# A change to a kernel

A Trainium2 kernel in raw Bass. Each change is traced through the code before it is run; then its result is given, and at the end why.

## The inputs

From the reference program:

~~~python
kernel_name = 'mk_adj_resnorm_d4_adj_r2_1c5449'
~~~

The reference program's inputs, by name, type and shape:

~~~text
x: float32 [64, 128, 256]
adj: float32 [64, 128, 128]
nodemask: bool [64, 128]
L0_gnn_W: float32 [256, 512]
L1_gnn_Wq_w: float32 [256, 256]
L1_gnn_Wq_b: float32 [256]
L1_gnn_Wk_w: float32 [256, 256]
L1_gnn_Wk_b: float32 [256]
L1_gnn_Wv_w: float32 [256, 256]
L1_gnn_Wv_b: float32 [256]
L2_gnn_W_qkv: float32 [256, 1536]
L2_gnn_W_out: float32 [512, 256]
L2_gnn_b_out: float32 [256]
L3_gnn_Wv: float32 [256, 256]
L3_gnn_bv: float32 [256]
L3_gnn_aw: float32 [512, 1]
L3_gnn_ab: float32 [1]
L3_gnn_Wk: float32 [3, 256, 256]
L3_gnn_bk: float32 [3, 256]
~~~

## The kernel

This version passes the check below. Parts that the changes do not touch are left out, as marked.

~~~python
from contextlib import ExitStack
import numpy as np
import concourse.bass as bass
from concourse import mybir
F32 = mybir.dt.float32
F32R = mybir.dt.float32r
U8 = mybir.dt.uint8
ALU = mybir.AluOpType
ACT = mybir.ActivationFunctionType
AX = mybir.AxisListType
N = 128
D = 256
C = D // 128
G = 2
# ... lines 15 to 18 left out
EPS_DEG, EPS_LN, EPS_ROW = 1e-6, 1e-5, 1e-12
BIG = float(np.finfo(np.float32).max)
SLOPE = 0.2
# ... lines 22 to 28 left out
eT01 PV0 ohi0 olo0 S1 E10 T10 x11 T11 eT11 PV1 ohi1 out1 hH1 hH2 hRs hN kXT kXhi kXlo ks y20 kyhi0 kylo0 Ty0 k1hi0 k1lo0 TT0 y21
kylo1 Ty1 k1hi1 k1lo1 kdg ksj kz kE kW kNm kT kThi kTlo kH1 kH2 yN""".split()
INNER_DONE = """mDeg mRdeg mSum mBn mRv aDen aRec aRden aBn aRsv gRow gM2 hR00 hR01 hR10 hR11 hBn hRsv kSc kSp kSl kDen kSum kBn kRsv kRsr""".split()
SETUP = "ident in_m in_p in_q in_a in_h in_k weights_mm weights_ev weights_hi weights_lo weights_pool gate edge_pe edge_act edge_dve edge_pool".split()
EDGE = {
    ("mW0", 1): 1, ("mA0", 1): 2, ("mW0", 2): 3, ("mA0", 2): 4, ("aG", 1): 5, ("aV", 1): 6, ("aV", 2): 7, ("aG", 2): 8,
    ("mA0", 3): 9, ("q0", 1): 10, ("aG", 3): 11, ("mW0", 4): 12, ("q0", 2): 13, ("mW0", 5): 14, ("v0", 2): 15,
# ... lines 36 to 43 stand in the diff
def build(nc, x, xt, adj, adjt, mask, maskT, wm, wq, wk, wvT, bv, columns, wqkv, wout, bout, wkvT, kab, wk3, bk3_rows, out):
    pairs = x.shape[0] // G
    with ExitStack() as ctx:
        def sb(name, *shape, dt=F32):
            return ctx.enter_context(nc.sbuf_tensor(name, [128, *shape], dt))
        S = {n: ctx.enter_context(nc.semaphore(n)) for n in DONE + INNER_DONE + SETUP}
# ... lines 50 to 59 left out
        ident, ones = sb("identity", 128), sb("ones", 2 * G)
        minus_half, minus_one, eps_ln = sb("minus_half", G), sb("minus_one", G), sb("eps_ln", G)
# ... lines 62 to 70 left out
        bk3_bc = sb("bk3_bc", D)
        x0, x1, x1b, x2, x2b, x3 = (sb(n, G, D) for n in "x0 x1 x1b x2 x2b x3".split())
        hh = {s: sb("h_" + s, G, D) for s in "mahk"}
        stats = {s: sb("stats_" + s, G, 6) for s in "mahk"}
        mv = {s: sb("mv_" + s, G, 2) for s in "mahk"}
        ve = {s: sb("ve_" + s, G) for s in "mahk"}
        rstd = {s: sb("rstd_" + s, G) for s in "mahk"}
        shift = {s: sb("shift_" + s, G) for s in "mahk"}
        xT = {s: parts("xT_" + s, C, G * N) for s in "mahk"}
        x0T, x1T = sb("x0T", C, G * N), sb("x1T", C, G * N)
        adj0T, adj1T, adj2, adj3 = (sb(n, G, N) for n in "adj0T adj1T adj2 adj3".split())
# ... lines 82 to 96 left out
        kT = work[:, 1024:2048].rearrange("p (m n) -> p m n", m=4)
# ... lines 98 to 101 left out
        ky2, ks, ks5 = parts("ky2", G, D), sb("ks", G, 2), sb("ks5", G)
        ky1 = parts("ky1", G, D)
        kl, kl5, kz, kw, kt = (sb(n, G, N) for n in "kl kl5 kz kw kt".split())
        kT_ = parts("kT_", G, N)
        kdg, ksp, ksl = parts("kdg", G, N), (sb("ksp", G, dt=F32R),), sb("ksl", G)
        ones_r = sb("ones_r", 128, dt=F32R)
        kden, krden = sb("kden", G), sb("krden", G)
        ksum = sb("ksum", G, D)
# ... lines 110 to 121 left out
        og = out.rearrange("(p g) n f -> p n g f", g=G)
# ... lines 123 to 126 left out
        def bank_of(product):
            return bank[BANK[product]]
        def as_f32(t):
            return t.bitcast(F32)
# ... lines 131 to 136 left out
        def _(sp):
            def load(signal, dst, src):
                sp.dma_start(dst, src).then_inc(S[signal], 16)
            def gate():
                sp.sem_inc(S["gate"], 1)
# ... lines 142 to 145 left out
            def before(op, p, step=1):
                if not isinstance(p, int) or p > 0:
                    sp.wait_ge(S[op], step * p)
# ... lines 149 to 168 left out
            def do_Lx0T(p):
                before("mXlo", p)
                gate()
                sp.dma_start(x0T[:].rearrange("p c n -> p (c n)"), xt[p]).then_inc(S["Lx0T"], 16)
            def do_LadjT0(p):
                before("mAlo", p)
                gate()
                sp.dma_start(adj0T[:].rearrange("p g n -> p (g n)"), adjt[p]).then_inc(S["LadjT0"], 16)
            def do_Lx0(p):
                before("mH2", p)
                gate()
                sp.dma_start(x0[:], xg[p]).then_inc(S["Lx0"], 16)
            def do_LadjT1(p):
                before("aP", p)
                gate()
                sp.dma_start(adj1T[:].rearrange("p g n -> p (g n)"), adjt[p]).then_inc(S["LadjT1"], 16)
            def do_Lmask(p):
                before("gM", p)
                gate()
                sp.dma_start(mrow8[:], mrowg[p].unsqueeze(0).broadcast_to([128, G * N]).rearrange("q (g n) -> q g n", g=G)).then_inc(S["Lmask"], 16)
                sp.dma_start(mcol8[:], mcolg[p]).then_inc(S["Lmask"], 16)
            def do_Ladj2(p):
                before("exs", p)
                gate()
                sp.dma_start(adj2[:].rearrange("p g n -> p (g n)"), adj[p]).then_inc(S["Ladj2"], 16)
            def do_Ladj3(p):
# ... lines 195 to 200 stand in the diff
                sp.dma_start(og[p], y[:]).then_inc(S["Sy"], 16)
            do_Lx0T(0); dWm(); dWp(); do_Ladj2(0); do_Ladj3(0); do_Lmask(0); do_Lx0T(1); do_LadjT0(0); do_Lx0(0); dWq(); dWa()
            do_LadjT0(1); do_LadjT1(0); dWh(); do_Lx0(1); do_Lx0T(2); dWk(); do_LadjT0(2); do_Lmask(1); do_Ladj2(1); do_Lx0T(3)
            do_Lx0(2); do_LadjT0(3); do_LadjT1(1); do_LadjT1(2); do_LadjT0(4); do_Lx0T(4); do_Lx0(3); do_Lx0T(5); do_LadjT0(5)
            do_Lx0(4); do_LadjT1(3); do_Ladj2(2); do_Ladj3(1); do_Lx0(5); do_Lmask(2); do_Lx0T(6); do_LadjT1(4); do_LadjT0(6)
            do_Ladj2(3); do_Lx0T(7); do_Ladj3(2); do_Lmask(3); do_Sy(0); do_Ladj2(4); do_LadjT1(5); do_Lx0(6); do_Lmask(4)
            do_LadjT0(7)
            with sp.Fori(8, pairs) as t:
                do_Lx0T(t); do_LadjT1(t - 2); do_Lx0(t - 1); do_Ladj3(t - 5); do_Lmask(t - 3); do_Sy(t - 7); do_LadjT0(t)
# ... lines 210 to 217 stand in the diff
                if edge:
                    instruction.then_inc(S["edge_pool"], 1)
            def gate():
                pool.sem_inc(S["gate"], 1)
            def before(op, n, step=1):
                if not isinstance(n, int) or n > 1:
                    pool.wait_ge(S[op], step * (n - 1))
            def ident_setup():
                pool.memset(ident[:], 0.0).then_inc(S["ident"], 1)
# ... lines 227 to 229 left out
                pool.memset(ones[:], 1.0).then_inc(S["ident"], 1)
                pool.wait_ge(S["ident"], 1)
                pool.affine_select(out=ident[:], in_=ident[:], compare_op=ALU.not_equal, fill=1.0, base=0,
                                   pattern=[[-1, 128]], channel_multiplier=1).then_inc(S["ident"], 1)
                pool.wait_ge(S["ident"], 3)
# ... lines 235 to 278 left out
            def do_x2b(n):
                pool.tensor_tensor(x2b[:], x2[:], bout_bc[:].unsqueeze(1).broadcast_to([128, G, D]), ALU.add).then_inc(S["x2b"], 1)
# ... lines 281 to 293 left out
            def do_exs(n):
                pool.wait_ge(S["ex"], n)
                pool.tensor_tensor(exs[:], ex[:], adj2[:], ALU.add).then_inc(S["exs"], 1)
            def do_mix(n):
                pool.wait_ge(S["exs"], n)
                pool.tensor_tensor(mix[:], exs[:], m2[:], ALU.mult).then_inc(S["mix"], 1)
            def do_hRs(n):
                pool.wait_ge(S["hH2"], n)
                pool.tensor_tensor(ve["h"][:], mv["h"][:, :, 1], eps_ln[:], ALU.add).then_inc(S["hRsv"], 1)
                pool.wait_ge(S["hRsv"], n)
                pool.tensor_tensor(rstd["h"][:], ve["h"][:], minus_half[:], ALU.pow).then_inc(S["hRs"], 1)
            def do_kdg(n):
                pool.wait_ge(S["ks"], n)
                pool.tensor_tensor(ksp[0][:], ks[:, :, 1], ones[:, 0:G], ALU.mult).then_inc(S["kSp"], 1)
                pool.tensor_tensor(kdg[0][:], ident[:].unsqueeze(1).broadcast_to([128, G, N]), ks[:, :, 1:2].broadcast_to([128, G, N]), ALU.mult)
                pool.wait_ge(S["kSp"], n)
                pool.tensor_tensor(ksl[:], ks[:, :, 1], as_f32(ksp[0][:]), ALU.subtract).then_inc(S["kSl"], 1)
                pool.wait_ge(S["kSl"], n)
                pool.tensor_tensor(kdg[1][:], ident[:].unsqueeze(1).broadcast_to([128, G, N]), ksl[:].unsqueeze(2).broadcast_to([128, G, N]), ALU.mult).then_inc(S["kdg"], 1)
            def do_kRs(n, edge=False):
                pool.wait_ge(S["kH2"], n)
                pool.tensor_tensor(shift["k"][:], mv["k"][:, :, 0], minus_one[:], ALU.mult)
                pool.tensor_tensor(ve["k"][:], mv["k"][:, :, 1], eps_ln[:], ALU.add).then_inc(S["kRsv"], 1)
                pool.wait_ge(S["kRsv"], n)
# ... lines 318 to 323 stand in the diff
            loW(); do_aP(2); do_mix(1); pool.wait_ge(S["in_h"], 16 * LOADS["h"]); do_x2b(1); do_mR(3); do_aPlo(2); do_mXlo(4)
            loH(); pool.wait_ge(S["edge_dve"], EDGE["aH2", 2]); do_aRs(2, edge=True); do_mAlo(4); do_aP(3); do_x1b(3); do_mR(4)
            do_mXlo(5); do_aPlo(3); do_mAlo(5); do_gM(2); do_exs(2); do_mix(2); do_hRs(1)
            pool.wait_ge(S["edge_dve"], EDGE["aH2", 3]); do_aRs(3); do_x2b(2); do_kdg(1); do_x1b(4); do_aP(4); do_mR(5)
            do_aPlo(4); do_exs(3); do_gM(3); do_mXlo(6); do_hRs(2); do_kRs(1); do_mAlo(6); pool.wait_ge(S["mN"], 5); do_x1b(5)
            pool.wait_ge(S["gM"], 3); do_mix(3)
            with pool.Fori(6, pairs) as t:
                do_aRs(t - 2); do_x2b(t - 3); do_kdg(t - 4); do_mXlo(t + 1); do_aP(t - 1); do_mR(t); do_aPlo(t - 1); do_gM(t - 2)
                do_x1b(t); do_hRs(t - 3); do_mAlo(t + 1); do_exs(t - 2); do_mix(t - 2); do_kRs(t - 4)
# ... lines 333 to 339 stand in the diff
                if edge:
                    instruction.then_inc(S["edge_pe"], 1)
            def product3(o, lhs, rhs, first=True, last=True, skip=False):
                pe.matmul(o, lhs[0], rhs[0], start=first, stop=False, skip_group_check=skip)
                pe.matmul(o, lhs[0], rhs[1], start=False, stop=False, skip_group_check=skip)
# ... lines 345 to 347 left out
            def before(op, n, step=1):
                if not isinstance(n, int) or n > 1:
                    pe.wait_ge(S[op], step * (n - 1))
            def pA():
                pe.wait_ge(S["ident"], 3)
# ... lines 353 to 381 left out
            def warm(name, count):
                for _ in range(count):
                    pe.matmul(bank_of(name)[:], Wm[0][:, 0, 0:128], Wm[0][:, 0], start=True, stop=True)
            def transposes(name, src):
                b = bank_of(name).rearrange("p (c g n) -> p c g n", c=C, g=G)
                for c in range(C):
                    for g in range(G):
                        mm = pe.transpose(b[:, c, g], src[:, g, c * 128:(c + 1) * 128], ident[:])
                return mm
# ... lines 391 to 441 left out
            def hop(g, columns, features):
                return product3(bank_of(f"y01{g}")[:, columns], part(kT_, every, g), part(features, every, g), first=False, skip=True)
# ... lines 444 to 506 left out
            def do_PV0(n):
                pe.wait_ge(S["eT00"], n)
                heads_values(0).then_inc(S["PV0"], 1)
            def do_out0(n):
                heads_out(0)
            def do_S1(n):
                heads_scores(1).then_inc(S["S1"], 1)
            def do_T10(n):
                heads_transpose(1, 0).then_inc(S["T10"], 1)
            def do_T11(n):
                heads_transpose(1, 1).then_inc(S["T11"], 1)
            def do_PV1(n):
                pe.wait_ge(S["eT11"], n)
# ... lines 520 to 528 stand in the diff
                hops_zero_one(0)
            def do_Ty0(n):
                hop(0, slice(D, 2 * D), ky2).then_inc(S["Ty0"], 1)
            def do_TT0(n):
                pe.wait_ge(S["k1lo0"], n)
                hop(0, slice(0, D), ky1).then_inc(S["TT0"], 1)
            def do_y21(n):
                pe.wait_ge(S["kXlo"], n)
                hop_two(1).then_inc(S["y21"], 1)
            def do_y011(n):
                hops_zero_one(1)
            def do_Ty1(n):
                pe.wait_ge(S["kTlo"], n)
# ... lines 542 to 548 stand in the diff
                    mm = pe.matmul(bank_of("ksj")[:, g * N:(g + 1) * N], ks[:, g, 1:2].broadcast_to([128, 128]), ident[:], start=True, stop=True)
                mm.then_inc(S["ksj"], 1)
            def do_ksj(n):
                pe.wait_ge(S["kdg"], n)
                for t in range(2):
                    mm = pe.matmul(bank_of("ksj")[:, 0:G * N], ones_r[:], kdg[t][:].rearrange("p g n -> p (g n)"), start=t == 0, stop=t == 1)
                mm.then_inc(S["ksj"], 1)
            def do_kT(n):
                pe.wait_ge(S["kNm"], n)
                for g in range(G):
                    mm = pe.transpose(bank_of("kT")[:, g * N:(g + 1) * N], kt[:, g], ident[:])
                mm.then_inc(S["kT"], 1)
            pRow(); pe.wait_ge(S["weights_lo"], WEIGHT["loM"]); pe.wait_ge(S["mXlo"], 1); do_mW1(1)
            pe.wait_ge(S["weights_lo"], WEIGHT["loM"]); do_mW0(1, edge=True); pA(); pe.wait_ge(S["mAlo"], 1); do_mA1(1)
            do_mA0(1, edge=True); pCol(); pe.wait_ge(S["mH1"], 1); do_mW0(2, edge=True); do_mW1(2); pe.wait_ge(S["ident"], 3)
# ... lines 564 to 570 left out
            pe.wait_ge(S["weights_pool"], WEIGHT["loQ"]); do_q1(1); pe.wait_ge(S["ek1"], 1); warm("aPV0", 5); do_aPV0(2)
# ... lines 572 to 591 left out
            pe.wait_ge(S["olo0"], 2); do_out0(2); do_aPV1(4); pe.wait_ge(S["edge_dve"], EDGE["olo1", 2]); do_out1(2)
            with pe.Fori(5, pairs) as t:
                do_k0(t - 2); do_v1(t - 2); pe.wait_ge(S["hH1"], t - 3); pe.wait_ge(S["kH1"], t - 4); do_S0(t - 2); do_S1(t - 2)
                pe.wait_ge(S["ev1"], t - 2); do_mW0(t + 1); do_aXT(t); do_kXT(t - 3); do_v0(t - 2); pe.wait_ge(S["x11"], t - 2)
                do_mW1(t + 1); do_aG(t); do_mA0(t + 1); do_y21(t - 3); do_y20(t - 3); do_mA1(t + 1); pe.wait_ge(S["aXf"], t)
                do_y011(t - 3); do_aV(t); pe.wait_ge(S["aGT"], t); do_x2T(t - 1); pe.wait_ge(S["mH1"], t + 1); do_T01(t - 2)
                pe.wait_ge(S["kylo0"], t - 3); do_aS(t); pe.wait_ge(S["kylo1"], t - 3); do_y010(t - 3); do_ksj(t - 3)
                pe.wait_ge(S["eT01"], t - 2); do_q1(t - 1); pe.wait_ge(S["aEx"], t); do_T11(t - 2); do_T00(t - 2); do_T10(t - 2)
                pe.wait_ge(S["kz"], t - 3); do_k1(t - 1); do_PV0(t - 2); pe.wait_ge(S["eq1"], t - 1); do_PV1(t - 2); do_kT(t - 3)
                do_q0(t - 1); pe.wait_ge(S["ek1"], t - 1); do_aPV0(t); pe.wait_ge(S["olo0"], t - 2); do_aPV1(t); do_out0(t - 2)
                do_Ty1(t - 3); do_Ty0(t - 3); do_out1(t - 2); do_TT1(t - 3); do_TT0(t - 3)
            do_k0(30); do_v1(30); pe.wait_ge(S["kH1"], 28); do_S0(30); do_S1(30); do_aXT(32); do_kXT(29); do_v0(30); do_aG(32)
            do_y21(29); do_y20(29); pe.wait_ge(S["aXf"], 32); do_y011(29); do_aV(32); pe.wait_ge(S["aGT"], 32); do_x2T(31)
            do_T01(30); pe.wait_ge(S["kylo0"], 29); do_aS(32); pe.wait_ge(S["kylo1"], 29); do_y010(29); do_ksj(29)
            pe.wait_ge(S["eT01"], 30); do_q1(31); pe.wait_ge(S["aEx"], 32); do_T11(30); do_T00(30); do_T10(30)
            pe.wait_ge(S["kz"], 29); do_k1(31); do_PV0(30); do_PV1(30); do_kT(29); do_q0(31); pe.wait_ge(S["ek1"], 31)
            do_aPV0(32); pe.wait_ge(S["olo0"], 30); do_aPV1(32); do_out0(30); do_Ty1(29); do_Ty0(29); do_out1(30); do_TT1(29)
            do_TT0(29); do_k0(31); do_v1(31); pe.wait_ge(S["kH1"], 29); do_S0(31); do_S1(31); do_kXT(30); do_v0(31); do_y21(30)
            do_y20(30); do_y011(30); do_x2T(32); do_T01(31); pe.wait_ge(S["kylo1"], 30); do_y010(30); do_ksj(30)
            pe.wait_ge(S["eT01"], 31); do_q1(32); do_T11(31); do_T00(31); pe.wait_ge(S["edge_act"], EDGE["ev0", 31]); do_T10(31)
            pe.wait_ge(S["kz"], 30); do_k1(32); do_PV0(31); do_PV1(31); do_kT(30); do_q0(32); pe.wait_ge(S["olo0"], 31)
            do_out0(31); do_Ty1(30); do_Ty0(30); do_out1(31); do_TT1(30); do_TT0(30); do_k0(32); do_v1(32)
            pe.wait_ge(S["kH1"], 30); do_S0(32); do_S1(32); pe.wait_ge(S["x01"], 32); warm("kXT", 4); do_kXT(31); do_v0(32)
# ... lines 615 to 623 stand in the diff
            def mark(instruction, edge):
                if edge:
                    instruction.then_inc(S["edge_act"], 1)
            def copy(dst, src):
                return act.activation(dst, src, ACT.Copy)
            def before(op, n, step=1):
                if not isinstance(n, int) or n > 1:
                    act.wait_ge(S[op], step * (n - 1))
            def hiM():
                act.wait_ge(S["in_m"], 16 * LOADS["m"])
                copy(Wm[0][:], wm_in)
                act.wait_ge(S["ident"], 3)
                copy(my[0][:, :, D:D + 2], ones[:].rearrange("p (g n) -> p g n", g=G)).then_inc(S["weights_hi"], 1)
            def hiV():
                act.wait_ge(S["in_a"], 16 * LOADS["a"])
                copy(Wv[0][:], wv_in)
                act.wait_ge(S["ident"], 3)
                copy(av[0][:, :, D:D + 2], ones[:].rearrange("p (g n) -> p g n", g=G)).then_inc(S["weights_hi"], 1)
# ... lines 642 to 758 left out
            def do_kyhi0(n):
                act.wait_ge(S["y20"], n)
                copy(ky2[0][:, 0], bank_of("y20")[:, 0:D]).then_inc(S["kyhi0"], 1)
            def do_k1hi0(n):
                act.wait_ge(S["Ty0"], n)
                copy(ky1[0][:, 0], bank_of("y010")[:, D:2 * D]).then_inc(S["k1hi0"], 1)
            def do_kyhi1(n, edge=False):
                act.wait_ge(S["y21"], n)
                mark(copy(ky2[0][:, 1], bank_of("y21")[:, 0:D]), edge)
            def do_k1hi1(n):
                act.wait_ge(S["Ty1"], n)
                copy(ky1[0][:, 1], bank_of("y011")[:, D:2 * D]).then_inc(S["k1hi1"], 1)
            def do_kz(n):
                act.wait_ge(S["ksj"], n)
                for g in range(G):
                    act.activation(kl[:, g], bank_of("ksj")[:, g * N:(g + 1) * N], ACT.Exp, bias=ks[:, g, 0:1])
                    last = act.activation(kl5[:, g], bank_of("ksj")[:, g * N:(g + 1) * N], ACT.Exp, bias=ks5[:, g:g + 1], scale=SLOPE)
                last.then_inc(S["kz"], 1)
            def do_kNm(n):
                act.wait_ge(S["kW"], n)
                for g in range(G):
                    last = act.activation(kt[:, g], kw[:, g], ACT.Copy, scale=krden[:, g:g + 1])
                last.then_inc(S["kNm"], 1)
            def do_kThi(n):
                act.wait_ge(S["kT"], n)
                copy(kT_[0][:], bank_of("kT")[:, 0:G * N].rearrange("p (g n) -> p g n", g=G)).then_inc(S["kThi"], 1)
            def do_yN(n):
                before("Sy", n, 16)
# ... lines 787 to 792 stand in the diff
            do_mE0(2); do_mE1(2); do_aXhi(1); do_mXhi(3); do_aXf(1); hiQ(); act.wait_ge(S["weights_lo"], WEIGHT["loP"])
            act.wait_ge(S["edge_pe"], EDGE["aG", 1]); do_aGT(1); do_ex(1); hiK(); do_aEx(1)
            act.wait_ge(S["weights_hi"], WEIGHT["hiV"]); act.wait_ge(S["edge_pe"], EDGE["aV", 1]); do_aVhi(1, edge=True)
            do_aPhi(1); act.wait_ge(S["weights_lo"], WEIGHT["loP"]); do_aE(1); do_aXhi(2); do_mE0(3)
            act.wait_ge(S["edge_pe"], EDGE["aV", 2]); do_aVhi(2); do_aXf(2); do_ex(2); act.wait_ge(S["edge_pe"], EDGE["aG", 2])
            do_aGT(2); do_mAhi(3); do_mE1(3); do_mXhi(4); do_hXhi(1); do_aEx(2); hiO(); do_aE(2); hiH(); do_aPhi(2)
            act.wait_ge(S["weights_mm"], WEIGHT["pCol"]); do_ek0(1); act.wait_ge(S["weights_lo"], WEIGHT["loM"])
            act.wait_ge(S["edge_pe"], EDGE["q0", 1]); do_eq0(1); act.wait_ge(S["weights_mm"], WEIGHT["pCol"])
            act.wait_ge(S["k1"], 1); do_ek1(1); act.wait_ge(S["weights_lo"], WEIGHT["loM"]); do_eq1(1); do_aXhi(3); do_aXf(3)
            do_mAhi(4); act.wait_ge(S["weights_lo"], WEIGHT["loV"]); do_ev1(1); do_E01(1, edge=True)
            act.wait_ge(S["edge_dve"], EDGE["x10", 1]); do_E10(1); act.wait_ge(S["edge_pe"], EDGE["aG", 3]); do_aGT(3)
            act.wait_ge(S["edge_pe"], EDGE["mW0", 4]); do_mE0(4); do_mE1(4); act.wait_ge(S["x00"], 1); do_E00(1); do_hXhi(2)
# ... lines 805 to 810 left out
            act.wait_ge(S["edge_pe"], EDGE["q0", 2]); do_eq0(2, edge=True); do_aXhi(4); do_ev1(2); do_E01(2); do_kXhi(1)
            do_aXf(4); do_mE1(5); do_E11(2); act.wait_ge(S["edge_pe"], EDGE["mW0", 5]); do_mE0(5); do_kyhi0(1)
            do_kyhi1(1, edge=True); do_E10(2); do_aGT(4); do_E00(2); act.wait_ge(S["edge_pe"], EDGE["v0", 2]); do_ev0(2)
# ... lines 814 to 816 left out
            do_E11(3); do_mE1(6); act.wait_ge(S["x00"], 3); do_E00(3); do_kyhi1(2); do_aGT(5); do_kyhi0(2); do_E10(3); do_hXhi(4)
            do_eT01(3); do_ev0(3); do_aEx(5); do_mXhi(7); do_aVhi(5); do_kz(2); act.wait_ge(S["T11"], 3); do_eT11(3); do_eT00(3)
            do_eT10(3); do_eq1(4); do_aPhi(5); do_kNm(2); act.wait_ge(S["k1"], 4); do_ek1(4); do_ohi0(3); do_yN(1); do_ohi1(3)
# ... lines 820 to 832 left out
            do_kyhi1(29); do_kyhi0(29); do_aGT(32); do_E00(30); do_hXhi(31); do_eT01(30); do_ev0(30); do_aEx(32); do_aVhi(32)
            do_kz(29); do_eq1(31); do_eT00(30); do_eT10(30); do_eT11(30); do_kNm(29); do_aPhi(32); do_aE(32); do_ohi0(30)
            do_ek1(31); do_ohi1(30); do_kThi(29); do_yN(28); do_k1hi1(29); do_k1hi0(29); do_eq0(31); do_ek0(31); do_ev1(31)
            do_ex(31); do_E01(31); do_kXhi(30); do_E11(31, edge=True); act.wait_ge(S["edge_dve"], EDGE["x10", 31]); do_E10(31)
            do_kyhi1(30); do_kyhi0(30); do_E00(31); do_hXhi(32); do_eT01(31); do_ev0(31, edge=True); do_kz(30); do_eq1(32)
            do_eT00(31); do_eT10(31); do_eT11(31); do_kNm(30); do_ohi0(31); do_ek1(32); do_ohi1(31); do_kThi(30); do_yN(29)
            do_k1hi1(30); do_k1hi0(30); do_eq0(32); do_ek0(32); do_ev1(32); do_ex(32); do_E01(32); do_kXhi(31)
# ... lines 840 to 847 stand in the diff
                if edge:
                    instruction.then_inc(S["edge_dve"], 1)
            def gate():
                dve.sem_inc(S["gate"], 1)
            def before(op, n, step=1):
                if not isinstance(n, int) or n > 1:
                    dve.wait_ge(S[op], step * (n - 1))
# ... lines 855 to 857 left out
            def loM():
                low(Wm, wm_in, every, "hiM")
                low(my, ones[:].rearrange("p (g n) -> p g n", g=G), (every, every, slice(D, D + 2)), "hiM").then_inc(S["weights_lo"], 1)
            def loV():
                low(Wv, wv_in, every, "hiV")
                low(av, ones[:].rearrange("p (g n) -> p g n", g=G), (every, every, slice(D, D + 2)), "hiV").then_inc(S["weights_lo"], 1)
# ... lines 864 to 999 left out
                dve.tensor_tensor(oT[1][:, 0], by_four(bank_of("PV0")), as_f32(oT[0][:, 0]), ALU.subtract).then_inc(S["olo0"], 1)
# ... lines 1001 to 1023 left out
            def do_M11(n, edge=False):
                dve.reciprocal(hr[:, 1, 4:8], hden[:, 1, 4:8]).then_inc(S["hR11"], 1)
# ... lines 1026 to 1030 left out
            def do_olo1(n, edge=False):
                dve.wait_ge(S["ohi1"], n)
                mark(dve.tensor_tensor(oT[1][:, 1], by_four(bank_of("PV1")), as_f32(oT[0][:, 1]), ALU.subtract), edge)
            def do_hH1(n):
                dve.wait_ge(S["out1"], n)
                dve.tensor_tensor(hh["h"][:], bank_of("out")[:].rearrange("p (g n) -> p g n", g=G), x2b[:], ALU.add).then_inc(S["hH1"], 1)
            def do_hH2(n):
                dve.wait_ge(S["hH1"], n)
                for g in range(G):
                    last = dve.bn_stats(stats["h"][:, g], hh["h"][:, g])
                last.then_inc(S["hBn"], 1)
                dve.wait_ge(S["hBn"], n)
                gate()
# ... lines 1044 to 1049 stand in the diff
                for g in range(G):
                    last = dve.tensor_scalar(x3[:, g], hh["h"][:, g], mv["h"][:, g, 0:1], rstd["h"][:, g:g + 1], ALU.subtract, ALU.mult)
                last.then_inc(S["hN"], 1)
            def do_kXlo(n):
                dve.wait_ge(S["kXhi"], n)
                dve.tensor_tensor(xT["k"][1][:], chunks(bank_of("kXT")), as_f32(xT["k"][0][:]), ALU.subtract).then_inc(S["kXlo"], 1)
            def do_ks(n):
                dve.wait_ge(S["kyhi0"], n)
                for g in range(G):
                    last = dve.tensor_tensor(ks[:, g], bank_of(f"y2{g}")[:, D:D + 2], ke2[:], ALU.add)
                last.then_inc(S["kSc"], 1)
                dve.wait_ge(S["kSc"], n)
                dve.tensor_scalar(ks5[:], ks[:, :, 0], SLOPE, None, ALU.mult).then_inc(S["ks"], 1)
            def do_kylo0(n):
                dve.tensor_tensor(ky2[1][:, 0], bank_of("y20")[:, 0:D], as_f32(ky2[0][:, 0]), ALU.subtract).then_inc(S["kylo0"], 1)
            def do_k1lo0(n):
                dve.wait_ge(S["k1hi0"], n)
                dve.tensor_tensor(ky1[1][:, 0], bank_of("y010")[:, D:2 * D], as_f32(ky1[0][:, 0]), ALU.subtract).then_inc(S["k1lo0"], 1)
            def do_kylo1(n):
                dve.tensor_tensor(ky2[1][:, 1], bank_of("y21")[:, 0:D], as_f32(ky2[0][:, 1]), ALU.subtract).then_inc(S["kylo1"], 1)
            def do_k1lo1(n):
                dve.wait_ge(S["k1hi1"], n)
                dve.tensor_tensor(ky1[1][:, 1], bank_of("y011")[:, D:2 * D], as_f32(ky1[0][:, 1]), ALU.subtract).then_inc(S["k1lo1"], 1)
            def do_kE(n):
                dve.wait_ge(S["kz"], n)
                dve.tensor_tensor(kz[:], kl[:], kl5[:], ALU.max).then_inc(S["kE"], 1)
            def do_kW(n):
                dve.wait_ge(S["kE"], n)
                dve.wait_ge(S["Ladj3"], 16 * n)
                for g in range(G):
                    last = dve.tensor_tensor_reduce(kw[:, g], kz[:, g], adj3[:, g], 1.0, EPS_ROW, ALU.mult, ALU.add, kden[:, g:g + 1])
                last.then_inc(S["kDen"], 1)
                dve.wait_ge(S["kDen"], n)
                dve.reciprocal(krden[:], kden[:]).then_inc(S["kW"], 1)
            def do_kTlo(n):
                dve.wait_ge(S["kThi"], n)
                dve.tensor_tensor(kT_[1][:], bank_of("kT")[:, 0:G * N].rearrange("p (g n) -> p g n", g=G), as_f32(kT_[0][:]), ALU.subtract).then_inc(S["kTlo"], 1)
            def do_kH1(n):
                dve.wait_ge(S["TT0"], n)
                for g in range(G):
                    last = dve.tensor_tensor(ksum[:, g], bank_of(f"y01{g}")[:, 0:D], bk3_bc[:], ALU.add)
                last.then_inc(S["kH1"], 1)
            def do_kH2(n):
                dve.wait_ge(S["kH1"], n)
                for g in range(G):
                    last = dve.scalar_tensor_tensor(out=hh["k"][:, g], in0=ksum[:, g], scalar=0.0, in1=x3[:, g], op0=ALU.max, op1=ALU.add)
                last.then_inc(S["kSum"], 1)
                dve.wait_ge(S["kSum"], n)
                for g in range(G):
                    last = dve.bn_stats(stats["k"][:, g], hh["k"][:, g])
                last.then_inc(S["kBn"], 1)
                dve.wait_ge(S["kBn"], n)
                gate()
# ... lines 1103 to 1108 stand in the diff
            do_aVlo(1); do_aXlo(2); do_aH1(1); do_mL0(3); do_aH2(1, edge=True); do_aR(2)
            dve.wait_ge(S["edge_pool"], EDGE["aRs", 1]); do_aN(1); do_mL1(3); do_aVlo(2); do_hXlo(1)
            dve.wait_ge(S["edge_pe"], EDGE["mA0", 3]); do_mH1(3); do_mH2(3); loO(); do_mN(3); do_aH1(2); do_aXlo(3)
            dve.wait_ge(S["weights_pool"], WEIGHT["loW"]); do_x01(1); do_aH2(2, edge=True)
            dve.wait_ge(S["weights_pool"], WEIGHT["loW"]); dve.wait_ge(S["S1"], 1); do_x10(1, edge=True)
            dve.wait_ge(S["weights_pool"], WEIGHT["loW"]); do_x11(1); dve.wait_ge(S["weights_pool"], WEIGHT["loW"]); do_x00(1)
            dve.wait_ge(S["edge_act"], EDGE["E01", 1]); do_M01(1); dve.wait_ge(S["edge_pool"], EDGE["aRs", 2]); do_aN(2)
            do_mL0(4); do_mL1(4); do_M10(1, edge=True); do_mH1(4); do_hXlo(2); do_M00(1)
            dve.wait_ge(S["edge_act"], EDGE["E11", 1]); do_M11(1, edge=True); do_mH2(4); do_aR(3)
            dve.wait_ge(S["edge_act"], EDGE["aVhi", 3]); do_aVlo(3); do_olo0(1); bk3(); do_mN(4); do_olo1(1, edge=True); do_aH1(3)
            do_aXlo(4); do_hH1(1); do_hH2(1); dve.wait_ge(S["gM"], 2); do_x11(2); do_x01(2); do_hN(1); do_x00(2)
            do_aH2(3, edge=True); do_kXlo(1); do_x10(2, edge=True); do_mL1(5); do_M01(2); do_aN(3); do_mL0(5)
            dve.wait_ge(S["edge_act"], EDGE["kyhi1", 1]); do_kylo1(1); dve.wait_ge(S["weights_lo"], WEIGHT["loP"]); do_ks(1)
            do_M11(2); do_kylo0(1); dve.wait_ge(S["edge_pe"], EDGE["mA0", 5]); do_mH1(5); do_M10(2, edge=True); do_hXlo(3)
            do_kE(1); do_kW(1); do_M00(2); dve.wait_ge(S["edge_act"], EDGE["aVhi", 4]); do_aVlo(4); do_kTlo(1); do_mH2(5)
            do_aR(4); do_k1lo1(1); do_k1lo0(1); do_olo0(2); dve.wait_ge(S["weights_lo"], WEIGHT["bk3"]); do_kH1(1)
# ... lines 1125 to 1131 left out
            do_x01(30); do_hN(29); do_x11(30); do_x10(30); do_aXlo(32); do_x00(30); do_kXlo(29); do_M01(30)
            dve.wait_ge(S["edge_act"], EDGE["E11", 30]); do_M11(30); do_aN(31); do_ks(29); do_kylo0(29); do_kylo1(29); do_M10(30)
            do_hXlo(31); do_M00(30); do_kE(29); do_kW(29); do_aR(32); do_aVlo(32); do_olo0(30); do_olo1(30); do_kTlo(29)
            do_aH1(32); do_k1lo1(29); do_k1lo0(29); do_aH2(32); do_hH1(30); do_kH1(29); do_hH2(30); do_kH2(29); do_x01(31)
            do_hN(30); do_x11(31); do_x10(31, edge=True); do_x00(31); do_kXlo(30); do_M01(31)
            dve.wait_ge(S["edge_act"], EDGE["E11", 31]); do_M11(31); do_aN(32); do_ks(30); do_kylo0(30); do_kylo1(30); do_M10(31)
            do_hXlo(32); do_M00(31); do_kE(30); do_kW(30); do_olo0(31); do_olo1(31); do_kTlo(30); do_k1lo1(30); do_k1lo0(30)
# ... lines 1139 to 1147 stand in the diff
    import concourse.bacc as bacc
    from concourse.bass_utils import run_bass_kernel_spmd
    a = {n: np.asarray(v) for n, v in inputs.items()}
    a["nodemask"] = a["nodemask"].view(np.uint8)
    a["nodemask_T"] = a["nodemask"].T
# ... lines 1153 to 1156 left out
    pairs = x.shape[0] // G
# ... lines 1158 to 1173 left out
~~~

## The check

Each version is built for the chip and then run in the instruction-level simulator with its race detector on. The run must end, and the outputs must be finite and agree with the reference within bounds. A version can fail by a data race, a semaphore race, a deadlock, NaN or inf, wrong values, a read of memory that it has not written, or a refusal by the build. The simulator fills memory that was never written with NaN and refuses most reads of bytes that still belong to an earlier tile. The race detector takes semaphore waits and drains, with what follows from them, as order. Queue order serves between TensorE's matmuls and transposes, except in the row-tile case below; on another engine it does not order a compute instruction's write after an earlier compute instruction's read, whatever the distance. It also counts as data races, when nothing orders them, two engines on one PSUM bank and 32-partition quadrant, reads included; two matmuls from different row tiles of one tiling mode into one bank and quadrant; and two Pool instructions in which different Q7 cores both read or both write the same 16 partitions, the cores being counted from each operand's start partition. A wait on an engine's compute instruction covers its earlier compute instructions. Most reads of SBUF or PSUM bytes last written under another tensor's name are refused, padding included.

## Change 1, to the kernel above

~~~diff
--- before.py
+++ after.py
@@ -36,8 +36,9 @@
     ("mA0", 5): 16, ("aVhi", 1): 1, ("E01", 1): 2, ("ev0", 1): 3, ("E11", 1): 4, ("aVhi", 3): 5, ("eq0", 2): 6,
     ("kyhi1", 1): 7, ("aVhi", 4): 8, ("E11", 30): 9, ("E11", 31): 10, ("ev0", 31): 11, ("E11", 32): 12, ("E00", 32): 13,
     ("ev0", 32): 14, ("aH2", 1): 1, ("aH2", 2): 2, ("x10", 1): 3, ("M10", 1): 4, ("M11", 1): 5, ("olo1", 1): 6,
-    ("aH2", 3): 7, ("x10", 2): 8, ("M10", 2): 9, ("olo1", 2): 10, ("x10", 31): 11, ("x10", 32): 12, ("M01", 32): 13,
+    ("aH2", 3): 7, ("x10", 2): 8, ("M10", 2): 9, ("olo1", 2): 10, ("x10", 31): 11, ("x10", 32): 12, ("M01", 32): 13, ("olo1", 32): 14,
     ("aRs", 1): 1, ("aRs", 2): 2, ("kRs", 31): 3, ("kRs", 32): 4,
+    ("TT1", 32): 17, ("kRs", 33): 5,
 }
 WEIGHT = {"pRow": 1, "pA": 2, "pCol": 3, "hiM": 1, "hiV": 2, "hiW": 3, "hiP": 4, "hiQ": 5, "hiK": 6, "hiO": 7, "hiH": 8, "loM": 1, "loV": 2, "loP": 3, "loO": 4, "bk3": 5, "loQ": 1, "loK": 2, "loW": 3, "loH": 4}
 LOADS = {"m": 1, "p": 3, "q": 2, "a": 2, "h": 3, "k": 2 * HOPS}
@@ -195,6 +196,10 @@
                 before("kW", p)
                 gate()
                 sp.dma_start(adj3[:].rearrange("p g n -> p (g n)"), adj[p]).then_inc(S["Ladj3"], 16)
+            def last_Sy(p, g, count):
+                sp.wait_ge(S["yN"], count)
+                gate()
+                sp.dma_start(og[p][:, g], y[:, g]).then_inc(S["Sy"], 16)
             def do_Sy(p):
                 sp.wait_ge(S["yN"], p + 1)
                 gate()
@@ -210,8 +215,8 @@
                 do_Ladj2(t - 3)
             do_LadjT1(30); do_Lx0(31); do_Ladj3(27); do_Lmask(29); do_Sy(25); do_Ladj2(29); do_LadjT1(31); do_Ladj3(28)
             do_Lmask(30); do_Sy(26); do_Ladj2(30); do_Ladj3(29); do_Lmask(31); do_Sy(27); do_Ladj2(31); do_Ladj3(30); do_Sy(28)
-            do_Ladj3(31); do_Sy(29); do_Sy(30); do_Sy(31)
-            sp.wait_ge(S["Sy"], 16 * pairs)
+            do_Ladj3(31); do_Sy(29); do_Sy(30); last_Sy(31, 1, 32); last_Sy(31, 0, 33)
+            sp.wait_ge(S["Sy"], 16 * (pairs + 1))
         @block.gpsimd
         def _(pool):
             def mark(instruction, edge):
@@ -318,6 +323,15 @@
                 pool.tensor_tensor(rstd["k"][:], ve["k"][:], minus_half[:], ALU.pow).then_inc(S["kRsr"], 1)
                 pool.wait_ge(S["kRsr"], n)
                 mark(pool.tensor_tensor(shift["k"][:], shift["k"][:], rstd["k"][:], ALU.mult), edge)
+            def last_kRs(g, count):
+                own = slice(g, g + 1)
+                pool.wait_ge(S["kH2"], count)
+                pool.tensor_tensor(shift["k"][:, own], mv["k"][:, own, 0], minus_one[:, own], ALU.mult)
+                pool.tensor_tensor(ve["k"][:, own], mv["k"][:, own, 1], eps_ln[:, own], ALU.add).then_inc(S["kRsv"], 1)
+                pool.wait_ge(S["kRsv"], count)
+                pool.tensor_tensor(rstd["k"][:, own], ve["k"][:, own], minus_half[:, own], ALU.pow).then_inc(S["kRsr"], 1)
+                pool.wait_ge(S["kRsr"], count)
+                pool.tensor_tensor(shift["k"][:, own], shift["k"][:, own], rstd["k"][:, own], ALU.mult).then_inc(S["edge_pool"], 1)
             ident_setup(); do_mXlo(1); do_mAlo(1); do_gM(1); do_mAlo(2); do_mXlo(2); do_mR(1)
             pool.wait_ge(S["in_a"], 16 * LOADS["a"]); pool.wait_ge(S["mN"], 1); do_x1b(1); do_mXlo(3); loQ(); do_mR(2); do_aP(1)
             do_aPlo(1); do_exs(1); loK(); do_x1b(2); pool.wait_ge(S["edge_dve"], EDGE["aH2", 1]); do_aRs(1, edge=True); do_mAlo(3)
@@ -333,7 +347,7 @@
             do_aRs(30); do_x2b(29); do_kdg(28); do_aP(31); do_mR(32); do_aPlo(31); do_gM(30); do_x1b(32); do_hRs(29); do_exs(30)
             do_mix(30); do_kRs(28); do_aRs(31); do_x2b(30); do_kdg(29); do_aP(32); do_aPlo(32); do_gM(31); do_hRs(30); do_exs(31)
             do_mix(31); do_kRs(29); do_aRs(32); do_x2b(31); do_kdg(30); do_gM(32); do_hRs(31); do_exs(32); do_mix(32); do_kRs(30)
-            do_x2b(32); do_kdg(31); do_hRs(32); do_kRs(31, edge=True); do_kRs(32, edge=True)
+            do_x2b(32); do_kdg(31); do_hRs(32); do_kRs(31, edge=True); last_kRs(1, 32); last_kRs(0, 33)
         @block.tensor
         def _(pe):
             def mark(instruction, edge):
@@ -520,9 +534,9 @@
                 heads_values(1).then_inc(S["PV1"], 1)
             def do_out1(n):
                 heads_out(1).then_inc(S["out1"], 1)
-            def do_kXT(n):
+            def do_kXT(n, source=x3):
                 pe.wait_ge(S["hN"], n)
-                transposes("kXT", x3).then_inc(S["kXT"], 1)
+                transposes("kXT", source).then_inc(S["kXT"], 1)
             def do_y20(n):
                 hop_two(0).then_inc(S["y20"], 1)
             def do_y010(n):
@@ -542,7 +556,15 @@
                 hop(1, slice(D, 2 * D), ky2).then_inc(S["Ty1"], 1)
             def do_TT1(n):
                 pe.wait_ge(S["k1lo1"], n)
-                hop(1, slice(0, D), ky1)
+                return hop(1, slice(0, D), ky1)
+            def last_kT(n):
+                pe.wait_ge(S["kNm"], n)
+                pe.transpose(bank_of("kT")[:, N:2 * N], kt[:, 1], ident[:]).then_inc(S["kT"], 1)
+                pe.wait_ge(S["kNm"], n + 1)
+                pe.transpose(bank_of("PV0")[:, 0:N], kt[:, 0], ident[:]).then_inc(S["kT"], 1)
+            def last_Ty0(count):
+                pe.wait_ge(S["kTlo"], count)
+                hop(0, slice(D, 2 * D), ky2).then_inc(S["Ty0"], 1)
             def do_ksj_plain(n):
                 pe.wait_ge(S["ks"], n)
                 for g in range(G):
@@ -615,9 +637,9 @@
             pe.wait_ge(S["x00"], 32); warm("y21", 3); do_y21(31); do_y20(31); do_y011(31)
             pe.wait_ge(S["edge_dve"], EDGE["M01", 32]); do_T01(32); pe.wait_ge(S["kylo1"], 31); do_y010(31); do_ksj(31)
             do_T11(32); do_T00(32); pe.wait_ge(S["edge_act"], EDGE["ev0", 32]); do_T10(32); do_PV0(32); do_PV1(32); do_kT(31)
-            pe.wait_ge(S["olo0"], 32); do_out0(32); do_Ty1(31); do_Ty0(31); do_out1(32); do_TT1(31); do_TT0(31)
-            pe.wait_ge(S["hH1"], 32); warm("kXT", 17); do_kXT(32); warm("y21", 5); do_y21(32); do_y20(32); do_y011(32)
-            pe.wait_ge(S["kylo1"], 32); do_y010(32); do_ksj_plain(32); warm("kT", 11); do_kT(32); do_Ty1(32); do_Ty0(32); do_TT1(32)
+            pe.wait_ge(S["olo0"], 32); do_out0(32); pe.wait_ge(S["edge_dve"], EDGE["olo1", 32]); do_out1(32); do_Ty1(31); do_Ty0(31); do_TT1(31); do_TT0(31)
+            pe.wait_ge(S["hH1"], 32); warm("kXT", 12); do_kXT(32, x1); pe.wait_ge(S["kH1"], 31); warm("y21", 5); do_y21(32); do_y20(32); do_y011(32)
+            do_ksj_plain(32); pe.wait_ge(S["kylo1"], 32); do_y010(32); warm("kT", 4); last_kT(32); do_Ty1(32); last_Ty0(33); do_TT1(32).then_inc(S["edge_pe"], 1)
             do_TT0(32)
         @block.scalar
         def _(act):
@@ -787,6 +809,19 @@
                 for g in range(G):
                     last = act.activation(y[:, g], hh["k"][:, g], ACT.Identity, bias=shift["k"][:, g:g + 1], scale=rstd["k"][:, g:g + 1])
                 last.then_inc(S["yN"], 1)
+            def last_kz(n, g):
+                act.wait_ge(S["ksj"], n)
+                act.activation(kl[:, g], bank_of("ksj")[:, g * N:(g + 1) * N], ACT.Exp, bias=ks[:, g, 0:1])
+                act.activation(kl5[:, g], bank_of("ksj")[:, g * N:(g + 1) * N], ACT.Exp, bias=ks5[:, g:g + 1], scale=SLOPE).then_inc(S["kz"], 1)
+            def last_kNm(g, count):
+                act.wait_ge(S["kW"], count)
+                act.activation(kt[:, g], kw[:, g], ACT.Copy, scale=krden[:, g:g + 1]).then_inc(S["kNm"], 1)
+            def last_kThi(g, count, src):
+                act.wait_ge(S["kT"], count)
+                copy(kT_[0][:, g], src).then_inc(S["kThi"], 1)
+            def last_yN(n, g):
+                before("Sy", n, 16)
+                act.activation(y[:, g], hh["k"][:, g], ACT.Identity, bias=shift["k"][:, g:g + 1], scale=rstd["k"][:, g:g + 1]).then_inc(S["yN"], 1)
             do_mXhi(1); hiM(); do_mAhi(1); act.wait_ge(S["weights_hi"], WEIGHT["hiM"]); do_mE1(1)
             act.wait_ge(S["weights_hi"], WEIGHT["hiM"]); act.wait_ge(S["edge_pe"], EDGE["mW0", 1]); do_mE0(1); hiV(); do_mXhi(2)
             act.wait_ge(S["edge_pe"], EDGE["mA0", 1]); do_mAhi(2); hiW(); hiP(); act.wait_ge(S["edge_pe"], EDGE["mW0", 2])
@@ -840,8 +875,10 @@
             do_E11(32, edge=True); act.wait_ge(S["edge_dve"], EDGE["x10", 32]); do_E10(32); do_kyhi1(31); do_kyhi0(31)
             do_E00(32, edge=True); do_eT01(32); do_ev0(32, edge=True); do_kz(31); do_eT00(32); do_eT10(32); do_eT11(32)
             do_kNm(31); do_ohi0(32); do_ohi1(32); do_kThi(31); do_yN(30); do_k1hi1(31); do_k1hi0(31); do_kXhi(32); do_kyhi1(32)
-            do_kyhi0(32); do_kz(32); do_kNm(32); do_kThi(32); act.wait_ge(S["edge_pool"], EDGE["kRs", 31]); do_yN(31); do_k1hi1(32); do_k1hi0(32)
-            act.wait_ge(S["edge_pool"], EDGE["kRs", 32]); do_yN(32)
+            do_kyhi0(32); last_kz(32, 1); last_kz(32, 0); last_kNm(1, 32); last_kNm(0, 33)
+            last_kThi(1, 32, bank_of("kT")[:, N:2 * N]); last_kThi(0, 33, bank_of("PV0")[:, 0:N])
+            act.wait_ge(S["edge_pool"], EDGE["kRs", 31]); do_yN(31); do_k1hi1(32); do_k1hi0(32)
+            act.wait_ge(S["edge_pool"], EDGE["kRs", 32]); last_yN(32, 1); act.wait_ge(S["edge_pool"], EDGE["kRs", 33]); last_yN(32, 0)
         @block.vector
         def _(dve):
             def mark(instruction, edge):
@@ -1044,6 +1081,11 @@
                 for g in range(G):
                     last = dve.bn_aggr(mv["h"][:, g], stats["h"][:, g])
                 last.then_inc(S["hH2"], 1)
+            def last_hN(n, dst):
+                dve.wait_ge(S["hRs"], n)
+                for g in range(G):
+                    last = dve.tensor_scalar(dst[:, g], hh["h"][:, g], mv["h"][:, g, 0:1], rstd["h"][:, g:g + 1], ALU.subtract, ALU.mult)
+                last.then_inc(S["hN"], 1)
             def do_hN(n):
                 dve.wait_ge(S["hRs"], n)
                 before("kH2", n)
@@ -1103,6 +1145,26 @@
                 for g in range(G):
                     last = dve.bn_aggr(mv["k"][:, g], stats["k"][:, g])
                 last.then_inc(S["kH2"], 1)
+            def last_kW(n, g, count):
+                dve.wait_ge(S["kz"], count)
+                dve.tensor_tensor(kz[:, g], kl[:, g], kl5[:, g], ALU.max).then_inc(S["kE"], 1)
+                dve.wait_ge(S["Ladj3"], 16 * n)
+                dve.wait_ge(S["kE"], count)
+                dve.tensor_tensor_reduce(kw[:, g], kz[:, g], adj3[:, g], 1.0, EPS_ROW, ALU.mult, ALU.add, kden[:, g:g + 1]).then_inc(S["kDen"], 1)
+                dve.wait_ge(S["kDen"], count)
+                dve.reciprocal(krden[:, g:g + 1], kden[:, g:g + 1]).then_inc(S["kW"], 1)
+            def last_kTlo(g, count, src):
+                dve.wait_ge(S["kThi"], count)
+                dve.tensor_tensor(kT_[1][:, g], src, as_f32(kT_[0][:, g]), ALU.subtract).then_inc(S["kTlo"], 1)
+            def last_kH(g, count):
+                dve.tensor_tensor(ksum[:, g], bank_of(f"y01{g}")[:, 0:D], bk3_bc[:], ALU.add).then_inc(S["kH1"], 1)
+                dve.wait_ge(S["kH1"], count)
+                dve.scalar_tensor_tensor(out=hh["k"][:, g], in0=ksum[:, g], scalar=0.0, in1=x1[:, g], op0=ALU.max, op1=ALU.add).then_inc(S["kSum"], 1)
+                dve.wait_ge(S["kSum"], count)
+                dve.bn_stats(stats["k"][:, g], hh["k"][:, g]).then_inc(S["kBn"], 1)
+                dve.wait_ge(S["kBn"], count)
+                gate()
+                dve.bn_aggr(mv["k"][:, g], stats["k"][:, g]).then_inc(S["kH2"], 1)
             loM(); do_mL1(1); do_mL0(1); dve.wait_ge(S["edge_pe"], EDGE["mA0", 1]); do_mH1(1); do_mH2(1); do_mN(1); loV(); loP()
             do_mL0(2); do_mL1(2); do_aXlo(1); dve.wait_ge(S["edge_pe"], EDGE["mA0", 2]); do_mH1(2); do_mH2(2)
             dve.wait_ge(S["weights_lo"], WEIGHT["loP"]); do_aR(1); do_mN(2); dve.wait_ge(S["edge_act"], EDGE["aVhi", 1])
@@ -1139,9 +1201,10 @@
             do_hH1(31); do_kH1(30); do_hH2(31); do_kH2(30); do_x01(32); do_hN(31); do_x11(32); do_x10(32, edge=True); do_x00(32)
             do_kXlo(31); do_M01(32, edge=True); dve.wait_ge(S["edge_act"], EDGE["E11", 32]); do_M11(32); do_ks(31); do_kylo0(31)
             do_kylo1(31); do_M10(32); dve.wait_ge(S["edge_act"], EDGE["E00", 32]); do_M00(32); do_kE(31); do_kW(31); do_olo0(32)
-            do_olo1(32); do_kTlo(31); do_k1lo1(31); do_k1lo0(31); do_hH1(32); do_kH1(31); do_hH2(32); do_kH2(31); do_hN(32)
-            do_kXlo(32); do_ks(32); do_kylo0(32); do_kylo1(32); do_kE(32); do_kW(32); do_kTlo(32); do_k1lo1(32); do_k1lo0(32)
-            do_kH1(32); do_kH2(32)
+            do_olo1(32, edge=True); do_kTlo(31); do_hH1(32); do_hH2(32); do_k1lo1(31); do_k1lo0(31)
+            last_hN(32, x1); do_kH1(31); do_kXlo(32); do_kH2(31); do_ks(32); do_kylo0(32); do_kylo1(32); last_kW(32, 1, 32); last_kW(32, 0, 33)
+            last_kTlo(1, 32, bank_of("kT")[:, N:2 * N]); last_kTlo(0, 33, bank_of("PV0")[:, 0:N]); do_k1lo1(32); do_k1lo0(32)
+            dve.wait_ge(S["edge_pe"], EDGE["TT1", 32]); last_kH(1, 32); dve.wait_ge(S["TT0"], 32); last_kH(0, 33)
 ARGS = ["x", "x_T", "adj_rows", "adj_T", "nodemask", "nodemask_T", "L0_gnn_W", "L1_gnn_Wq_w", "L1_gnn_Wk_w", "L1_gnn_Wv_w", "L1_gnn_Wv_b",
         "columns", "L2_gnn_W_qkv", "L2_gnn_W_out", "L2_gnn_b_out", "L3_gnn_Wv", "L3_gnn_ab", "L3_gnn_Wk", "L3_gnn_bk"]
 def kernel(**inputs):
~~~

### Trace

1. Hunks in order.
- EDGE gains olo1/32=14 (DVE), TT1/32=17 (PE), kRs/33=5 (Pool).
- SP: the last store splits into `last_Sy(31,1,32)` and `last_Sy(31,0,33)`; the final wait is 16*(pairs+1).
- Pool: `last_kRs(1,32)` and `last_kRs(0,33)` work on column slices of shift, ve, rstd and mv.
- PE: `do_kXT` takes a source and `do_TT1` returns its matmul. `last_kT` uses banks kT and PV0; `last_Ty0` is new. The tail moves out1(32) before Ty1(31), ksj_plain before the kylo1 wait, and adds a kH1 wait.
- ACT: kz, kNm, kThi and yN are split by group, g=1 first.
- DVE: `last_hN` writes x1. kW, kTlo and kH are split, and hH1/hH2(32) move before k1lo(31).

2. Edge numbers. The DVE marks run x10/32=12, M01/32=13, then `do_olo1(32, edge=True)`=14. The old PE maximum is 16, so TT1(32) makes 17. `hop` returns `product3(...)`, already used with `.then_inc`, so the new return value is valid. Pool marks kRs(31)=3, then the two last_kRs give 4 and 5. All agree.

3. Does out1(32) lose cover by moving? Ty1(31) used to wait kTlo>=31, which follows olo1(32) on DVE. The added wait edge_dve>=14 gives the same cover. DVE now takes hH1(32) after kTlo(31). It needs out1(32), which needs only olo1(32), earlier on DVE. Ty1(31) needs kTlo(31), also earlier, and k1lo(31) comes later. There is no cycle.

4. Can DVE at `last_hN(32, x1)` hang? It waits hRs>=32. Pool's order is x2b(32), kdg(31), hRs(32), kRs(31). hRs(32) needs hH2(32), already issued, and kdg(31) needs ks(31), earlier. kRs(31) needs kH2(31), but stands after hRs. The chain moves.

5. Is x1 free? The visible Pool reader is x1b(32), which precedes hRs(32) on Pool, so the hRs wait covers it. PE's aXT(32), whose body is left out, precedes out1(32), and hH1(32) waited out1. x1 keeps its own name. x3 still holds pair 31 for `do_kH2(31)`, which now follows last_hN; this explains the omitted kH2 wait. `last_kH` reads x1[:,g]: hN>=32 lets PE transpose, ACT copies, and DVE waits kXhi>=32 in kXlo(32), so the same-engine read is ordered by waits.

6. PE once got "kH1(31) finished" from hN(32), because kH1 preceded hN. Now hN comes first. Question: does y21(32) overwrite a y01 bank still being read? `pe.wait_ge(S["kH1"], 31)` stands before warm y21. DVE reaches kH1(31) directly after last_hN; it waits TT0(31), which PE issues before kXT(32). The warm kXT writes after hH1(32) were already concurrent with kH1(31) in the old order. The hole closes.

7. ksj_plain(32) before kylo1(32): does ksj share a bank with y20 or y21, still read by kylo0/kylo1? The BANK lines are left out. In the printed loop, `wait kylo0; do_aS(t); wait kylo1; do_y010; do_ksj` runs with aEx awaited only later, before T11. The kylo0 wait disappears in the iteration without aS, so it points to aS sharing with y20; ksj follows aS before aS is consumed, so ksj is elsewhere. Similarly the kylo1 wait protects y010 taking y21's bank, and y010 is live until TT0 while ksj is written beside it. The printed order supports distinct banks, though the map itself is not printed. ksj's data need only ks>=32, which it waits for.

8. Split softmax. ACT increments kz to 32 after g=1 and 33 after g=0. DVE waits 32, writes kz[:,1], increments kE to 32, waits Ladj3>=512 and kE>=32, then kDen=32, then kW=32. The second trip uses 33 for kz, kE, kDen and kW; its Ladj3 wait stays at 512. ACT may write kl[:,0] while DVE reads kl[:,1], and read kw[:,1] while DVE writes kw[:,0]; these bytes are disjoint. Overwrites of pair 31: ACT had waited kW(31); DVE had waited kDen(31), and kThi(31), which follows kNm(31). Ordered.

9. `last_kT` waits kNm 32, transposes kt[:,1] into bank kT, then waits 33 and transposes kt[:,0] into bank PV0. Is PV0 free? PE waited olo0>=32, covering ohi0/olo0. Could it hold y010 or y011? In the loop PV0(t-2) is issued between y010(t-3) and Ty0(t-3), while both y01 accumulators are live, so no. Could it be bank kT? The loop issues kT before awaiting olo0, so no. Were it ksj, y20 or kXT, readers are finished by kNm=33. ACT/DVE reads of kT during PE's PV0 write therefore use separate banks. ACT reading PV0 while DVE subtracts from kT is separate too.

10. kThi is 32 then 33, kTlo 32 then 33. Ty1(32) waits kTlo>=32 and uses kT_ group 1; last_Ty0 waits 33 and uses group 0. ky2 low parts are covered by kylo1>=32, after kylo0 on DVE. TT1 waits k1lo1, TT0 waits k1lo0. DVE waits edge_pe 17 and reads y011 while PE may write y010, another live full bank. The second half waits TT0>=32.

11. Does hh["k"][:,1] get overwritten while yN(31) reads it? edge_pe 17 follows k1lo1(32), which follows k1hi1(32), which stands after yN(31) on ACT. Closed. mv["k"] is likewise covered: yN(31) waited edge_pool 3. The chain ksum→kH1, hh→kSum, stats→kBn has a wait at each link with counts 32 and 33. Pool waits kH2 32/33, kRsv and kRsr 32/33; shift and rstd of pair 31 were consumed before kH2=32.

12. Stores. Both last_yN waits are Sy>=16*31=496, the store of p=30. The second is already satisfied by the first, and later increments cannot weaken it. Store g=1 waits yN>=32, store g=0 waits 33; y[:,1] is read while y[:,0] is written, disjoint. `og[p][:, g]` is [128,256]. Total Sy is 31*16+32=528=16*33. The two final DMAs may overlap, but the only later wait needs every increment.

13. New operands: Pool touches only SBUF, [128,1] slices; DVE takes one PSUM input per instruction. Legal. Nothing found fails. The riskiest new access is the ksj_plain write before kylo1, supported by the printed aS/y010/ksj order; next is PV0, closed by olo0>=32 and kNm>=33. The forecast is a pass, with the unseen bank map as the main doubt.

Verdict before the run: it passes the check (chance of passing: 86 in 100).

### Result

The version passed the check. It also gave the right result on a Trainium2 chip.

## Why change 1 passed

A near version failed with a data race:

~~~text
RaceCondition: Single-core race (core 0)
READ(oT_hi) without proper synchronization with prior op WRITE(oT_hi) which is Activation instruction #1850, but this READ is only synchronized with Activation instructions through #1849.
Prior Instruction I-3241 : ACT Activation wait:S[PV1]>=32 out=[dt.float32r@oT_hi_set+512:[[1024, 128], [1, 512]]] in=[dt.float32@bank7_set:[[512, 128], [1, 512]], 0, 1, 0] func=ActivationFunctionType.Copy  update:S[ohi1]++1
[cut]
~~~

From that version to this one:

~~~diff
--- before.py
+++ after.py
@@ -37,5 +37,5 @@
     ("kyhi1", 1): 7, ("aVhi", 4): 8, ("E11", 30): 9, ("E11", 31): 10, ("ev0", 31): 11, ("E11", 32): 12, ("E00", 32): 13,
     ("ev0", 32): 14, ("aH2", 1): 1, ("aH2", 2): 2, ("x10", 1): 3, ("M10", 1): 4, ("M11", 1): 5, ("olo1", 1): 6,
-    ("aH2", 3): 7, ("x10", 2): 8, ("M10", 2): 9, ("olo1", 2): 10, ("x10", 31): 11, ("x10", 32): 12, ("M01", 32): 13,
+    ("aH2", 3): 7, ("x10", 2): 8, ("M10", 2): 9, ("olo1", 2): 10, ("x10", 31): 11, ("x10", 32): 12, ("M01", 32): 13, ("olo1", 32): 14,
     ("aRs", 1): 1, ("aRs", 2): 2, ("kRs", 31): 3, ("kRs", 32): 4,
     ("TT1", 32): 17, ("kRs", 33): 5,
@@ -638,6 +638,6 @@
             pe.wait_ge(S["edge_dve"], EDGE["M01", 32]); do_T01(32); pe.wait_ge(S["kylo1"], 31); do_y010(31); do_ksj(31)
             do_T11(32); do_T00(32); pe.wait_ge(S["edge_act"], EDGE["ev0", 32]); do_T10(32); do_PV0(32); do_PV1(32); do_kT(31)
-            pe.wait_ge(S["olo0"], 32); do_out0(32); do_out1(32); do_Ty1(31); do_Ty0(31); do_TT1(31); do_TT0(31)
-            pe.wait_ge(S["hH1"], 32); warm("kXT", 12); do_kXT(32, x1); warm("y21", 5); do_y21(32); do_y20(32); do_y011(32)
+            pe.wait_ge(S["olo0"], 32); do_out0(32); pe.wait_ge(S["edge_dve"], EDGE["olo1", 32]); do_out1(32); do_Ty1(31); do_Ty0(31); do_TT1(31); do_TT0(31)
+            pe.wait_ge(S["hH1"], 32); warm("kXT", 12); do_kXT(32, x1); pe.wait_ge(S["kH1"], 31); warm("y21", 5); do_y21(32); do_y20(32); do_y011(32)
             do_ksj_plain(32); pe.wait_ge(S["kylo1"], 32); do_y010(32); warm("kT", 4); last_kT(32); do_Ty1(32); last_Ty0(33); do_TT1(32).then_inc(S["edge_pe"], 1)
             do_TT0(32)
@@ -1202,5 +1202,5 @@
             do_kXlo(31); do_M01(32, edge=True); dve.wait_ge(S["edge_act"], EDGE["E11", 32]); do_M11(32); do_ks(31); do_kylo0(31)
             do_kylo1(31); do_M10(32); dve.wait_ge(S["edge_act"], EDGE["E00", 32]); do_M00(32); do_kE(31); do_kW(31); do_olo0(32)
-            do_olo1(32); do_kTlo(31); do_hH1(32); do_hH2(32); do_k1lo1(31); do_k1lo0(31)
+            do_olo1(32, edge=True); do_kTlo(31); do_hH1(32); do_hH2(32); do_k1lo1(31); do_k1lo0(31)
             last_hN(32, x1); do_kH1(31); do_kXlo(32); do_kH2(31); do_ks(32); do_kylo0(32); do_kylo1(32); last_kW(32, 1, 32); last_kW(32, 0, 33)
             last_kTlo(1, 32, bank_of("kT")[:, N:2 * N]); last_kTlo(0, 33, bank_of("PV0")[:, 0:N]); do_k1lo1(32); do_k1lo0(32)
~~~

The easiest break is moving `do_out1(32)` ahead of `do_Ty1(31)`. In the kernel before the change, `do_Ty1(31)` first waited for kTlo to reach 31. On DVE, `do_kTlo(31)` stands after `do_olo1(32)`, which itself waits for ohi1, so that wait also covered both parts of oT that out1 reads.

Moved up, out1 has only `pe.wait_ge(S["olo0"], 32)` before it, and that reaches ACT only through ohi0(32). The near version's message shows this gap. The write with `update:S[ohi1]++1` is Activation #1850, and the reader is synchronized only through #1849. The reader is likely the PE matmul of out1(32); the message does not name it.

The passing version marks `do_olo1(32, edge=True)` as 14 and waits for it with `EDGE["olo1", 32]` before out1. The rule comes from the check: only waits and drains, with what follows from them, order two engines.

The second added line is `pe.wait_ge(S["kH1"], 31)`. `last_hN` now precedes `do_kH1(31)`, so hN no longer implies that kH1 has read its banks before the `warm("y21", 5)` matmuls write. The message shows no fault there; a version lacking only that wait was not run.

The trace in hindsight. The forecast was right. Step 3 decided it: it found the cover lost by moving out1 and the edge wait that restores it. Step 6 closed the second lost order, kH1 before hN, with the added kH1 wait. Recounted: olo1/32 is 14, TT1/32 is 17, kRs/33 is 5, 16*31=496, and 496+32=528=16*33. Step 7 inferred the ksj bank from the printed loop order, because the bank map is left out, and its reason for the kylo1 wait is a guess. Step 9 likewise inferred where PV0 lies. The pass settles both doubts for the checker, and the chip run gave the right result. Step 5 leaned on the left-out body of aXT.

To carry over. When an instruction moves ahead of others on its queue, list the waits it used to inherit from them, and what each implied through the order on the other engine. Do the same when the instruction whose semaphore is awaited moves ahead of one that it used to cover.
